# A change to a kernel

A Trainium2 kernel in Tile. Each change is traced through the code before it is run; then its result is given, and at the end why.

## The reference

~~~python
import numpy as np
import jax
import jax.numpy as jnp
def _softmax(x, axis=-1):
    return jax.nn.softmax(x, axis=axis)
def _gelu(x):
    return jax.nn.gelu(x, approximate=True)
def _silu(x):
    return jax.nn.silu(x)
def _sigmoid(x):
    return jax.nn.sigmoid(x)
def _layernorm(x, axis=-1, eps=1e-05):
    m = jnp.mean(x, axis=axis, keepdims=True)
    v = jnp.var(x, axis=axis, keepdims=True)
    return (x - m) / jnp.sqrt(v + eps)
def _scatter_add(tgt, idx, src, axis=0):
    return tgt.at[idx].add(src)
def _segment_sum(src, seg, n):
    return jax.ops.segment_sum(src, seg, n)
kernel_name = 'mk_cond_resid_d1_seqx_r2_26c2ff'
def setup_inputs(seed: int=0):
    np.random.seed(seed)
    _w = jnp.asarray
    def _rec_inputs():
        import jax
        import jax.numpy as jnp
        _rk = jax.random.key(seed)
        x = -0.000125 + 0.9999 * jax.random.normal(jax.random.fold_in(_rk, 1), (32, 512, 512), jnp.float32)
        _lenS = 512 - jax.random.randint(jax.random.fold_in(_rk, 7), (32,), 0, max(1, 512 // 4) + 1, jnp.int32)
        _lenS2 = 512 - jax.random.randint(jax.random.fold_in(_rk, 8), (32,), 0, max(1, 512 // 4) + 1, jnp.int32)
        cond_1024 = -0.00493535 + 1.00056 * jax.random.normal(jax.random.fold_in(_rk, 11), (32, 512), jnp.float32)
        return (x, cond_1024)
    x, cond_1024 = _rec_inputs()
    def _L0_cond_setup():
        import jax, jax.numpy as jnp
        import numpy as np
        import math
        N, T, D, H = (64, 256, 512, 512)
        def lstm_forward(x, h0, Wx, Wh, b):
            Hd = h0.shape[1]
            xW = jnp.einsum('ntd,dg->ntg', x, Wx) + b
            c0 = jnp.zeros_like(h0)
            def step(carry, xw_t):
                prev_h, prev_c = carry
                a = xw_t + prev_h @ Wh
                i = jax.nn.sigmoid(a[:, :Hd])
                f = jax.nn.sigmoid(a[:, Hd:2 * Hd])
                o = jax.nn.sigmoid(a[:, 2 * Hd:3 * Hd])
                g = jnp.tanh(a[:, 3 * Hd:])
                next_c = f * prev_c + i * g
                next_h = o * jnp.tanh(next_c)
                return ((next_h, next_c), next_h)
            (_, _), hs = jax.lax.scan(step, (h0, c0), jnp.swapaxes(xW, 0, 1))
            return jnp.swapaxes(hs, 0, 1)
        key = jax.random.key(seed)
        k1, k2, k3, k4 = jax.random.split(key, 4)
        x = jax.random.normal(k1, (N, T, D), dtype=jnp.float32)
        h0 = jax.random.normal(k2, (N, H), dtype=jnp.float32)
        Wx = jax.random.normal(k3, (D, 4 * H), dtype=jnp.float32) / math.sqrt(D)
        Wh = jax.random.normal(k4, (H, 4 * H), dtype=jnp.float32) / math.sqrt(H)
        b = jnp.zeros((4 * H,), dtype=jnp.float32)
        return {'x': x, 'h0': h0, 'Wx': Wx, 'Wh': Wh, 'b': b}
    _L0_cond_all = _L0_cond_setup()
    _L0_cond_in = {k: v for k, v in _L0_cond_all.items() if k in ('Wx', 'Wh', 'b')}
    del _L0_cond_all
    return {'x': x, 'cond_1024': cond_1024, 'L0_cond_Wx': _L0_cond_in['Wx'], 'L0_cond_Wh': _L0_cond_in['Wh'], 'L0_cond_b': _L0_cond_in['b']}
def reference(x, cond_1024, L0_cond_Wx, L0_cond_Wh, L0_cond_b):
    import jax
    import jax.numpy as jnp
    def _L0_cond_ref(x, h0, Wx, Wh, b):
        import jax, jax.numpy as jnp
        import numpy as np
        import math
        N, T, D, H = (64, 256, 512, 512)
        def lstm_forward(x, h0, Wx, Wh, b):
            Hd = h0.shape[1]
            xW = jnp.einsum('ntd,dg->ntg', x, Wx) + b
            c0 = jnp.zeros_like(h0)
            def step(carry, xw_t):
                prev_h, prev_c = carry
                a = xw_t + prev_h @ Wh
                i = jax.nn.sigmoid(a[:, :Hd])
                f = jax.nn.sigmoid(a[:, Hd:2 * Hd])
                o = jax.nn.sigmoid(a[:, 2 * Hd:3 * Hd])
                g = jnp.tanh(a[:, 3 * Hd:])
                next_c = f * prev_c + i * g
                next_h = o * jnp.tanh(next_c)
                return ((next_h, next_c), next_h)
            (_, _), hs = jax.lax.scan(step, (h0, c0), jnp.swapaxes(xW, 0, 1))
            return jnp.swapaxes(hs, 0, 1)
        return lstm_forward(x, h0, Wx, Wh, b)
    x = x + _L0_cond_ref(x, cond_1024, L0_cond_Wx, L0_cond_Wh, L0_cond_b)
    return x
_drawn_inputs = setup_inputs
def setup_inputs(seed=0):
    import zlib
    import numpy as np
    out = dict(_drawn_inputs(seed))
    spreads = {'L0_cond_b': (0.0, 0.1)}
    factors = {}
    for name, (base, spread) in spreads.items():
        noise = np.random.default_rng([zlib.crc32(name.encode()), seed]).standard_normal(out[name].shape)
        drawn = base * np.exp(spread * noise) if base else spread * noise
        out[name] = jnp.asarray(drawn.astype(out[name].dtype))
    for name, factor in factors.items():
        out[name] = (out[name] * factor).astype(out[name].dtype)
    return out
~~~

## The kernel

This version passes the check below.

~~~python
from contextlib import ExitStack
import concourse.bass as bass
import concourse.tile as tile
from concourse import mybir
from concourse._compat import with_exitstack
F32 = mybir.dt.float32
AF = mybir.ActivationFunctionType
PSUM = bass.MemoryType.PSUM
DRAM = bass.MemoryType.DRAM
P = 128
B = 32
T = 512
NJ = 4
G = 4
TC = 8
NCHUNK = T // TC
H = P // 2
W = G * P
HW = G * H
HEAD = 20
GS = 24
NG = 20
TAIL = T - HEAD - NG * GS
R = 20
TAU = (1, 0, 2)
NS = NG * R
KEPT = 5
PARKED = 14
SEEDED = (7, *range(11, T))
AHEAD = 28
STREAM0 = HEAD + GS - AHEAD
END = HEAD + GS * NG - AHEAD
SPLIT = END + 2
LATE = (454, 456, 458, 460, 462, 470, 471)
FIRST = 7
HEAD_PLAINS = ((14, 15), (6, 16), (5, 17), (18, 19), (8, 11), (12,), (13,), (10,), (9,))
HEAD_STREAM = (0, 0, 0, 0, 0, 0, 36, 36, 60, 60, 60, 60, 64, 60, 64, 60)
AHEAD_OF_CELL = {8: 4}
V_DIRECT = (0, 2, 6, 9, 18, 19)
V_FIRST = (1,)
V_NEXT = (3,)
V_STEPS = ((4, 5, 7), (8, 10), (11, 12, 13, 14), (15, 16, 17))
V_ROOMS = (0, 1, 2, 3, 4, 5, 2, 1, 3, 0, 4, 5, 3, 2)
U_SUMS = {6: {3: 1, 5: -1}, 7: {1: 1, 6: 1}, 8: {2: 1, 3: -1}, 9: {2: 1, 7: -1}, 10: {0: 1, 1: -1}, 11: {0: 1, 4: -1}}
U_OF = [
    {2: -1, 4: 1}, {5: 1}, {4: 1, 5: -1}, {2: 1}, {2: 1, 5: -1},
    {8: 1}, {6: 1}, {0: -1, 5: 1}, {0: 1}, {1: -1, 5: 1},
    {10: 1}, {2: 1}, {9: 1}, {7: 1}, {8: 1},
    {10: 1}, {0: -1, 7: 1}, {0: 1}, {11: 1}, {9: 1, 11: 1},
]
V_SUMS = {8: {0: 1, 4: 1}, 9: {3: 1, 7: 1}, 10: {5: 1, 8: -1}, 11: {6: 1, 8: -1}, 12: {6: 1, 9: 1}, 13: {5: 1, 9: -1}}
V_OF = [
    {1: 1}, {9: 1}, {3: 1}, {1: 1, 13: 1}, {13: 1},
    {5: 1, 7: -1}, {5: 1}, {12: 1}, {2: 1, 12: 1}, {6: 1},
    {6: 1, 7: 1}, {2: 1, 11: 1}, {11: 1}, {8: 1}, {4: -1, 6: 1},
    {4: -1, 5: 1}, {10: 1}, {1: 1, 10: 1}, {2: 1}, {0: 1},
]
W_SUMS = {
    20: {6: -1, 13: 1}, 21: {1: 1, 7: -1}, 22: {12: -1, 9: 1}, 23: {1: 1, 4: -1}, 24: {16: 1, 20: 1},
    25: {3: 1, 23: 1}, 26: {14: 1, 22: 1}, 27: {15: 1, 24: 1}, 28: {9: 1, 21: 1},
}
W_OF = [
    {27: 1}, {17: 1, 24: 1}, {8: 1, 28: -1}, {10: -1, 28: 1},
    {13: 1, 26: 1}, {6: 1, 25: 1}, {11: 1, 13: 1, 22: 1}, {6: 1, 5: 1, 23: 1},
    {19: -1, 26: 1, 27: 1}, {0: 1, 25: 1}, {18: -1, 8: 1, 21: -1}, {1: 1, 2: 1},
]
BIAS_OF = {1: "b3", 3: "b1-b3", 8: "b2+b3", 11: "b2-b0", 13: "b0", 17: "b1-b0"}
ROW = ((1, 0), (5, 0), (6, 1), (3, 1), (7, 2), (2, 2), (4, 3))
LEFT = {1: 0, 2: 1, 4: 2, 5: 3, 6: 4, 7: 5, 3: 6}
RIGHT = {1: 0, 5: 1, 3: 2, 6: 3, 2: 4, 7: 5, 4: 6}
FILL = 107.0
PROD = 4 * 108.0
PLAIN = 16 * 214.4
def cost_dve(cols):
    return 150 + 1.05 * cols
class Weighted:
    def __init__(self):
        self.exprs = {}
        for i, terms in W_SUMS.items():
            self.exprs[i] = dict(terms)
        for i, terms in enumerate(W_OF):
            self.exprs["out", i] = dict(terms)
        self.uses = {}
        for terms in self.exprs.values():
            for i in terms:
                self.uses[i] = self.uses.get(i, 0) + 1
@with_exitstack
def kernel_body(
    ctx: ExitStack,
    tc: tile.TileContext,
    x: bass.AP,
    xg: bass.AP,
    h0: bass.AP,
    wx: bass.AP,
    wh: bass.AP,
    bias: bass.AP,
    out: bass.AP,
):
    nc = tc.nc
    add, sub = nc.vector.tensor_add, nc.vector.tensor_sub
    const = ctx.enter_context(tc.tile_pool(name="const", bufs=1))
    work = ctx.enter_context(tc.tile_pool(name="work", bufs=1))
    dram = ctx.enter_context(tc.tile_pool(name="dram", bufs=1, space=DRAM))
    psum = ctx.enter_context(tc.tile_pool(name="psum", bufs=1, space=PSUM))
    xbank = [psum.tile([P, W], F32, name=f"xbank_{i}") for i in range(5)]
    bbank = psum.tile([P, W], F32, name="bbank")
    gbank = [psum.tile([P, W], F32, name=f"gbank_{i}") for i in range(2)]
    NC = 11
    r1 = const.tile([P, 8, 4, HW], F32, name="r1")
    cbuf = const.tile([P, NC, 4, HW], F32, name="cbuf")
    r2 = cbuf[:, 0:8]
    wh_sb = const.tile([P, NJ, NJ, W], F32, name="wh_sb")
    vring = const.tile([P, 3, 7, HW], F32, name="vring")
    ubuf = const.tile([P, 6, 7, P], F32, name="ubuf")
    xs0 = const.tile([P, 6, 8, P], F32, name="xs0")
    xs1 = r1[:, 0:6].rearrange("p a b c -> p (a b c)").rearrange("p (k s m) -> p k s m", k=6, s=8)
    xs = [xs0, xs1]
    xnat = const.tile([P, 3, TC, NJ, B], F32, name="xnat")
    seeds_own = const.tile([P, 2, W], F32, name="seeds_own")
    seeds = [r1[:, 6 + i // 2, i % 2 * 2 : i % 2 * 2 + 2].rearrange("p s c -> p (s c)") for i in range(4)]
    seeds += [seeds_own[:, i] for i in range(2)]
    bias_full = const.tile([P, W], F32, name="bias_full")
    xw = const.tile([P, 3, W], F32, name="xw")
    vdram = dram.tile([R + 3, P, 7, HW], F32, name="vdram")
    xwd = [dram.tile([6, P, NJ, W], F32, name=f"xwd_{i}") for i in range(2)]
    kept = dram.tile([HEAD - PARKED, P, W], F32, name="kept")
    spare = xnat[:, 2].rearrange("p t q b -> p (t q b)").rearrange("p (s c) -> p s c", s=4)
    def buf_of(i):
        return spare if i == NC else cbuf[:, i]
    def xslot(c):
        return 2 if c in (2, NCHUNK - 1) else c % 2
    def load_x(c, a=0, b=TC):
        nc.sync.dma_start(
            out=xnat[:, xslot(c), a:b].rearrange("p t q b -> p (t q b)"), in_=x[c][:, a * P : b * P]
        )
    def x_of(t):
        return xnat[:, xslot(t // TC), t % TC]
    x_early = seeds_own[:, 0].rearrange("p (t q b) -> p t q b", t=TC // 2, q=NJ)
    def x_plain(t):
        return x_early[:, t % 4] if T - 12 <= t < T - TC else x_of(t)
    late_weights = [False]
    late_r = xs0.rearrange("p k s m -> p k (s m)").rearrange("p k (s c) -> p k s c", s=4)
    def raw(blk):
        return (late_r if late_weights[0] and blk < 6 else r1)[:, blk]
    def plain_block(t, c, bank):
        ko, ki = divmod(c, 2)
        for j in range(NJ):
            w = raw(ko * 4 + j)
            dst = bank[j * B : (j + 1) * B]
            pieces = [(dst[:, 0:HW], w[:, 2 * ki + 1]), (dst[:, HW:W], w[:, 2 * ki])]
            for n, (d, m) in enumerate(pieces):
                nc.tensor.matmul(
                    d, x_of(t)[:, c], m, start=c == 0 and n == 0, stop=True, skip_group_check=True
                )
    def plain_part(t, c, q, n, bank):
        ko, ki = divmod(c, 2)
        a = q % 2 * P
        for j in range(NJ):
            nc.tensor.matmul(
                bank[j * B : (j + 1) * B, q * P : (q + n) * P],
                x_plain(t)[:, c],
                raw(ko * 4 + j)[:, 2 * ki + 1 - q // 2, a : a + n * P],
                start=c == 0 and q == 0,
                stop=True,
                skip_group_check=True,
            )
    def late_load(c, a, b):
        rows = wx[c].rearrange("p (j s c) -> p j s c", j=NJ, s=2)
        dst = late_r if a < 6 else r1
        return lambda: nc.sync.dma_start(
            out=dst[:, a:b, c % 2 * 2 : c % 2 * 2 + 2], in_=rows[:, a % 4 : a % 4 + b - a]
        )
    late_loads = [late_load(0, 0, 4), late_load(1, 0, 4), late_load(2, 4, 6), late_load(3, 4, 6)]
    late_loads += [lambda: nc.sync.dma_start(out=seeds_own[:, 0], in_=x[NCHUNK - 2][:, TC // 2 * P : TC * P])]
    late_loads += [late_load(2, 6, 8), late_load(3, 6, 8)]
    state = {}
    sring = [work.tile([P, 2, 4, H], F32, name=f"s_{i}") for i in range(2)]
    oring = [work.tile([P, 2, H], F32, name=f"o_{i}") for i in range(1)]
    prod = work.tile([P, 2, 2, H], F32, name="prod")
    tanh_c = work.tile([P, P], F32, name="tanh_c")
    hbuf = work.tile([P, P], F32, name="hbuf")
    htr = [work.tile([P, NJ, B], F32, name=f"ht_{i}") for i in range(2)]
    ocr = [work.tile([P, 2, NJ, B], F32, name=f"oc_{i}") for i in range(2)]
    x_last = vring[:, 0, 0, 0:P]
    h_init = htr[1]
    state["ht"] = h_init
    HALVES = [slice(0, H), slice(H, P)]
    PAIRS = [[xbank[0], xbank[1]], [gbank[0], gbank[1]]]
    def is_split(t):
        return t >= SPLIT
    def bank_of(t):
        if t < 9:
            g0, g1 = gbank
            return [g0, g1, xbank[3], xbank[4], xbank[0], g1, g0, g1, xbank[4]][t]
        return gbank[t % 2]
    def half_of(t, i):
        if is_split(t):
            return PAIRS[t % 2][i][:, 0:HW]
        return bank_of(t)[:, i * HW : (i + 1) * HW]
    def h_part(t):
        if is_split(t):
            order = [(i, k) for i, ks in ((0, (0, 1)), (1, (0,)), (0, (2, 3)), (1, (1, 2, 3))) for k in ks]
        else:
            order = [(None, k) for k in range(NJ)]
        for i, k in order:
            dst = bank_of(t) if i is None else half_of(t, i)
            for j in range(NJ):
                m = wh_sb[:, k, j] if i is None else wh_sb[:, k, j, i * HW : (i + 1) * HW]
                nc.tensor.matmul(
                    dst[j * B : (j + 1) * B], state["ht"][:, k], m, start=False, stop=True, skip_group_check=True
                )
    def cell(t):
        n, tt = divmod(t, TC)
        s, nxt = sring[t % 2], sring[(t + 1) % 2]
        o = oring[0]
        ht = htr[t % 2]
        by_gate = lambda a: a.rearrange("p (h g u) -> p h g u", g=G, u=H)
        for part in [(0,), (1,)] if is_split(t) else [(0, 1)]:
            i = slice(part[0], part[-1] + 1)
            units = slice(H * part[0], H * (part[-1] + 1))
            g = by_gate(half_of(t, part[0])) if is_split(t) else by_gate(bank_of(t))
            for n_, u in enumerate(part):
                nc.scalar.activation(s[:, u, 0:2], g[:, n_, 0:2], AF.Sigmoid)
                nc.scalar.activation(s[:, u, 2], g[:, n_, 3], AF.Tanh)
            nc.scalar.activation(o[:, i], g[:, :, 2], AF.Sigmoid)
            for u in part:
                nc.vector.tensor_mul(prod[:, u], s[:, u, 0:2], s[:, u, 2:4])
                add(nxt[:, u, 3], prod[:, u, 0], prod[:, u, 1])
            for u in part:
                nc.scalar.activation(tanh_c[:, HALVES[u]], nxt[:, u, 3], AF.Tanh)
            for u in part:
                nc.vector.tensor_mul(hbuf[:, HALVES[u]], o[:, u], tanh_c[:, HALVES[u]])
                if t < T - 1:
                    nc.vector.transpose(ht[:, 2 * u : 2 * u + 2].rearrange("p q b -> p (q b)"), hbuf[:, HALVES[u]])
            if t == T - 1:
                add(tanh_c[:, units], hbuf[:, units], x_last[:, units])
                nc.sync.dma_start(out=out[n][:, tt * P + units.start : tt * P + units.stop], in_=tanh_c[:, units])
        if t == T - 1:
            return
        state["ht"] = ht
        oc = ocr[t // 2 % 2]
        (nc.gpsimd if t < T - 8 else nc.vector).tensor_add(oc[:, tt % 2], x_of(t), ht)
        if tt % 2 == 1 or t == T - 2:
            m = tt % 2 + 1
            stores.append(
                lambda: nc.sync.dma_start(
                    out=out[n][:, (tt + 1 - m) * P : (tt + 1) * P],
                    in_=oc[:, 0:m].rearrange("p t q b -> p (t q b)"),
                )
            )
            if t == T - 2:
                stores.pop()()
    stores = []
    free_c = [*range(6), 8, 9, 10]
    last_x = []
    free_u = [2, 3, 4, 5, 0, 1]
    room = {"dve": 0.0}
    def take(pool):
        assert pool, "no buffer left"
        return pool.pop(0)
    def flat(a):
        return a.rearrange("p a b -> p (a b)")
    slots = {}
    class Group:
        def __init__(self, g):
            self.g = g
            self.w = Weighted()
            self.left = {i: dict(t) for i, t in self.w.exprs.items()}
            self.part = {}
            self.have = {}
            self.uses = dict(self.w.uses)
            self.users = {}
            for e, terms in self.w.exprs.items():
                for i in terms:
                    self.users.setdefault(i, []).append(e)
            self.u = {}
            self.u_uses = {}
            for terms in [*U_SUMS.values(), *U_OF]:
                for i in terms:
                    if i > 5:
                        self.u_uses[i] = self.u_uses.get(i, 0) + 1
            self.u_slot = {}
    groups = {}
    wqueue = []
    done_blocks = []
    def group(g):
        if g not in groups:
            groups[g] = Group(g)
        return groups[g]
    def c_of(i):
        return flat(buf_of(i))
    def ready(gr, src):
        for e in gr.users.get(src, ()):
            left = gr.left[e]
            avail = [i for i in left if i in gr.have]
            if e in gr.part or len(avail) >= 2:
                while avail:
                    if e not in gr.part:
                        a = next((i for i in avail if left[i] > 0), None)
                        if a is None or len(avail) < 2:
                            break
                        avail.remove(a)
                        b = avail.pop(0)
                        wqueue.append((gr, e, a, b, left.pop(b)))
                        left.pop(a)
                        gr.part[e] = True
                    else:
                        b = avail.pop(0)
                        wqueue.append((gr, e, None, b, left.pop(b)))
            if len(gr.w.exprs[e]) == 1:
                output(gr, e, gr.have[src], src)
    def output(gr, e, buf, src):
        done_blocks.append((gr, e[1], buf, src))
    def release(gr, i):
        gr.uses[i] -= 1
        if gr.uses[i] == 0:
            free_c.append(gr.have[i])
    def w_op():
        gr, e, a, b, sign = wqueue.pop(0)
        op = add if sign > 0 else sub
        bb = gr.have[b]
        if a is None:
            dst = src = gr.part[e]
        else:
            src = gr.have[a]
            if gr.uses[a] == 1:
                dst, gr.uses[a] = src, 0
            elif gr.uses[b] == 1:
                dst, gr.uses[b] = bb, 0
            else:
                dst = take(free_c)
            gr.part[e] = dst
            if gr.uses[a]:
                gr.uses[a] -= 1
        op(c_of(dst), c_of(src), c_of(bb))
        if gr.uses[b]:
            release(gr, b)
        room["dve"] -= cost_dve(1024)
        if not gr.left[e] and not any(q[0] is gr and q[1] == e for q in wqueue):
            if isinstance(e, tuple):
                output(gr, e, dst, None)
            else:
                gr.have[e] = dst
                ready(gr, e)
        store_blocks()
    def store_blocks():
        for gr, o, buf, src in done_blocks:
            mo, j = divmod(o, 4)
            tau = TAU.index(mo)
            nc.sync.dma_start(
                out=xwd[gr.g % 2][2 * tau : 2 * tau + 2, :, j].rearrange("m p c -> p m c"),
                in_=buf_of(buf).rearrange("p (m n) c -> p m (n c)", m=2),
            )
            if src is None:
                free_c.append(buf)
            else:
                release(gr, src)
            gr.stored = getattr(gr, "stored", 0) + 1
        done_blocks.clear()
    def u_block(gr, i):
        if i < 6:
            return flat(xs[gr.g % 2][:, i, 1:8])
        return flat(ubuf[:, gr.u[i]])
    def u_op(gr, terms):
        (a, sa), (b, sb) = sorted(terms.items(), key=lambda v: -v[1])
        dst = take(free_u)
        (add if sb > 0 else sub)(flat(ubuf[:, dst]), u_block(gr, a), u_block(gr, b))
        room["dve"] -= cost_dve(896)
        for i in (a, b):
            if i > 5:
                gr.u_uses[i] -= 1
                if gr.u_uses[i] == 0:
                    free_u.append(gr.u[i])
        return dst
    u_made = [0]
    def make_sum(gr, i):
        if i > 5 and i not in gr.u:
            for k in U_SUMS[i]:
                make_sum(gr, k)
            gr.u[i] = u_op(gr, U_SUMS[i])
    def make_u(slot):
        while u_made[0] <= min(slot, NS - 1):
            gr = group(u_made[0] // R)
            s = u_made[0] % R
            terms = U_OF[s]
            for i in terms:
                make_sum(gr, i)
            gr.u_slot[s] = u_op(gr, terms) if len(terms) > 1 else None
            u_made[0] += 1
    def left_of(gr, s, r):
        if gr.u_slot[s] is not None:
            return ubuf[:, gr.u_slot[s], LEFT[r]]
        (i,) = U_OF[s]
        if i < 6:
            return xs[gr.g % 2][:, i, 1 + LEFT[r]]
        return ubuf[:, gr.u[i], LEFT[r]]
    def left_done(gr, s):
        if gr.u_slot[s] is not None:
            free_u.append(gr.u_slot[s])
        else:
            (i,) = U_OF[s]
            if i > 5:
                gr.u_uses[i] -= 1
                if gr.u_uses[i] == 0:
                    free_u.append(gr.u[i])
    def load_group(g):
        nc.sync.dma_start(
            out=xs[g % 2][:, :, 0:4],
            in_=xg[g].rearrange("p (k s m) -> p k s m", k=6, s=4),
        )
    def pair_sum(g, i):
        z = xs[g % 2]
        a21, a11, a12, a22, s1, s2, s3, s4 = (z[:, :, n] for n in range(8))
        if i == 0:
            add(s1, a21, a22)
        elif i == 1:
            sub(s2, s1, a11)
        elif i == 2:
            sub(s3, a11, a21)
        else:
            sub(s4, a12, s2)
        room["dve"] -= cost_dve(768)
    items = []
    for row in range(NS + 3):
        for r, back in ROW:
            if 0 <= row - back < NS:
                items.append((row, row - back, r))
    pos = [0]
    finished = []
    wait_at_end = [False]
    def emit_matmuls(n):
        while n > 0 and pos[0] < 4 * len(items):
            i, q = divmod(pos[0], 4)
            row, slot, r = items[i]
            gr, s = group(slot // R), slot % R
            xb = xbank[slot % 5]
            if q == 0 and any(f in finished for f in needs(slot, r)):
                if wait_at_end[0]:
                    return
                evacuate()
            if r == 2:
                dst = bbank[:, slot % 2 * HW : (slot % 2 + 1) * HW]
            elif r in (5, 3):
                dst = xb[:, HW:W]
            else:
                dst = xb[:, 0:HW]
            start = q == 0 and (r == 2 or (r == 1 and s not in BIAS_OF))
            size = 4 if q == 0 and n >= 4 else 2
            cols = slice(q * HW // 4, (q + size) * HW // 4)
            for j in range(4):
                nc.tensor.matmul(
                    dst[j * B : (j + 1) * B, cols],
                    left_of(gr, s, r)[:, j * B : (j + 1) * B],
                    vring[:, row % 3, RIGHT[r], cols],
                    start=start,
                    stop=True,
                    skip_group_check=True,
                )
            pos[0] += size
            n -= size
            if pos[0] % 4 == 0:
                finished.append((slot, r))
                if r == 4:
                    left_done(gr, s)
    def needs(slot, r):
        if r == 1:
            return ((slot - 5, 4),)
        if r == 2:
            return ((slot - 2, 2),)
        return {5: (), 6: ((slot, 5),), 3: ((slot, 5),), 7: ((slot, 3),), 4: ((slot, 7),)}[r]
    seeded = [0]
    def seed_banks(n):
        last = (pos[0] + n - 1) // 4
        for i in range(seeded[0], min(last + 1, len(items))):
            row, slot, r = items[i]
            if r == 1 and slot % R in BIAS_OF:
                nc.scalar.copy(xbank[slot % 5], seed_tile[BIAS_OF[slot % R]])
        seeded[0] = max(seeded[0], last + 1)
    def u_ahead(n):
        last = min((pos[0] + n - 1) // 4, len(items) - 1)
        if last >= 0:
            make_u(max(items[i][1] for i in range(max(0, last - 7), last + 1)))
    def evacuate():
        for slot, r in finished:
            gr, s = group(slot // R), slot % R
            xb = xbank[slot % 5]
            if r == 5:
                gr.have[s, "c"] = take(free_c)
                t = buf_of(gr.have[s, "c"])
                nc.scalar.copy(t[:, 0:4:3], xb.rearrange("p (n c) -> p n c", n=2))
                continue
            if r in (1, 6):
                continue
            t = buf_of(gr.have[s, "c"])
            if r == 2:
                add(t[:, 0], bbank[:, slot % 2 * HW : (slot % 2 + 1) * HW], t[:, 0])
                room["dve"] -= cost_dve(256)
            elif r == 3:
                nc.scalar.copy(t[:, 1], xb[:, 0:HW])
                add(t[:, 1], xb[:, HW:W], t[:, 1])
                room["dve"] -= cost_dve(256)
            elif r == 7:
                add(t[:, 3], xb[:, 0:HW], t[:, 3])
                room["dve"] -= cost_dve(256)
            else:
                nc.scalar.copy(t[:, 2], xb[:, 0:HW])
                gr.have[s] = gr.have.pop((s, "c"))
                ready(gr, s)
        finished.clear()
    v_loaded = [0]
    def load_v(row):
        rr = row % R
        cut = min(2 * rr + 2, 7)
        parts = []
        if row < NS:
            parts.append((rr, 0, cut))
        if row >= R and cut < 7:
            parts.append((rr + R, cut, 7))
        for n, a, b in parts:
            nc.sync.dma_start(out=vring[:, row % 3, a:b], in_=vdram[n, :, a:b])
    def load_v_ahead():
        row = items[min(pos[0] // 4, len(items) - 1)][0]
        while v_loaded[0] <= min(row + 2, NS + 2):
            load_v(v_loaded[0])
            v_loaded[0] += 1
    def load_xw(t):
        dst = xw[:, t % 3]
        if t < HEAD:
            nc.sync.dma_start(out=dst, in_=kept[t - PARKED])
            return
        g, n = divmod(t - HEAD, GS)
        assert getattr(group(g), "stored", 0) >= 4 * (n // 8 + 1), (t, group(g).__dict__.get("stored"))
        m, q = divmod(n, 4)
        for j in range(NJ):
            nc.sync.dma_start(out=dst[j * B : (j + 1) * B], in_=xwd[g % 2][m, q * B : (q + 1) * B, j])
    xw_late = {}
    def seed_step(t):
        src = xw_late[t] if t in xw_late else xw[:, t % 3]
        if is_split(t):
            for i in range(2):
                nc.scalar.copy(half_of(t, i), src[:, i * HW : (i + 1) * HW])
        else:
            nc.scalar.copy(bank_of(t), src)
    vroom = [vring[:, i] for i in range(3)] + [
        ubuf[:, 2 * i : 2 * i + 2].rearrange("p a b c -> p (a b c)").rearrange("p (k c) -> p k c", k=7) for i in range(3)
    ]
    rooms = list(V_ROOMS)
    vt = {}
    def tail_sums(a, b):
        z, w = r1[:, a:b], r2[:, a:b]
        b12, b11, b22, b21 = (z[:, :, i] for i in range(4))
        t1, t2, t3, n4 = (w[:, :, i] for i in range(4))
        return [
            lambda: sub(t1, b12, b11),
            lambda: sub(t3, b22, b12),
            lambda: sub(t2, b22, t1),
            lambda: sub(n4, b21, t2),
        ]
    def v_parts(i):
        if i < 8:
            return r1[:, i, 1:4], r2[:, i, 0:3], r2[:, i, 3]
        return split_parts(vroom[vt[i]])
    def split_parts(v):
        return v[:, 0:5:2], v[:, 1:6:2], v[:, 6]
    def v_add(terms):
        (a, sa), (b, sb) = sorted(terms.items(), key=lambda v: -v[1])
        op = add if sb > 0 else sub
        dst = rooms.pop(0)
        if a > 7 and b > 7:
            op(flat(vroom[dst]), flat(vroom[vt[a]]), flat(vroom[vt[b]]))
        else:
            for d, pa, pb in zip(split_parts(vroom[dst]), v_parts(a), v_parts(b)):
                op(d, pa, pb)
        return dst
    def v_store(s, parts, whole=None):
        dma = lambda o, i: nc.sync.dma_start(out=o, in_=i)
        rows = vdram.rearrange("r p k c -> p r (k c)")
        def skewed(a, n):
            first = rows[:, s : s + 1, a * HW : (a + n) * HW]
            return bass.AP(
                tensor=first.tensor,
                offset=first.offset,
                ap=[first.ap[0], [P * 7 * HW + 2 * HW, 3], [1, n * HW]],
            )
        if whole is None:
            dma(skewed(0, 1), parts[0])
            dma(skewed(1, 1), parts[1])
        else:
            dma(skewed(0, 2), whole[:, 0:6].rearrange("p (d k) c -> p d (k c)", d=3))
        dma(vdram[s + 3, :, 6], parts[2])
    def v_sum(i):
        if i > 7 and i not in vt:
            for k in V_SUMS[i]:
                v_sum(k)
            vt[i] = v_add(V_SUMS[i])
    def v_slot(s):
        terms = V_OF[s]
        for i in terms:
            v_sum(i)
        if len(terms) > 1:
            d = v_add(terms)
            v_stores.append(lambda: v_store(s, split_parts(vroom[d]), vroom[d]))
        else:
            (i,) = terms
            parts = v_parts(i)
            v_stores.append(lambda: v_store(s, parts, vroom[vt[i]] if i > 7 else None))
    v_stores = []
    def flush_v():
        for f in v_stores:
            f()
        v_stores.clear()
    names = ("b0", "b1-b0", "b2-b0", "b2+b3", "b3", "b1-b3")
    seed_tile = {n: seeds[i] for i, n in enumerate(names)}
    def load_seeds(pairs, queue):
        for i, j in pairs:
            queue.dma_start(out=seeds[i], in_=bias[j : j + 1].to_broadcast([P, W]))
    def split_seeds(of):
        for i in of:
            sub(seeds[i][:, HW:W], seeds[i][:, HW:W], seeds[i][:, 0:HW])
    def early_seeds():
        split_seeds((4, 5))
        sub(seeds[5], seeds[5], seeds[4])
    raw_seeds = [cbuf[:, 6 + i // 2, i % 2 * 2 : i % 2 * 2 + 2].rearrange("p s c -> p (s c)") for i in range(4)]
    def load_raw_seeds():
        for i in range(3):
            nc.sync.dma_start(out=raw_seeds[i], in_=bias[i : i + 1].to_broadcast([P, W]))
    def late_seeds():
        q = raw_seeds
        for v in q[0:3]:
            sub(v[:, HW:W], v[:, HW:W], v[:, 0:HW])
        add(q[3], q[2], seeds[4])
        sub(q[2], q[2], q[0])
        sub(q[1], q[1], q[0])
    def move_seeds():
        whole = lambda t: t.rearrange("p a s c -> p (a s c)")
        nc.sync.dma_start(out=whole(r1[:, 6:8]), in_=whole(cbuf[:, 6:8]))
    parks = [cbuf[:, 8 + i // 2, i % 2 * 2 : i % 2 * 2 + 2].rearrange("p s c -> p (s c)") for i in range(6)]
    park_banks = [xbank[1], xbank[2], bbank]
    kept_stores = []
    parked = []
    def park_bank(p):
        if p not in parked:
            parked.append(p)
        return park_banks[parked.index(p) % 3]
    def keep(p):
        if p not in SEEDED:
            add(bank_of(p), bank_of(p), bias_full)
            return
        if p < PARKED:
            add(xw[:, p % 3], park_bank(p), bias_full)
            return
        n = p - PARKED
        dst = parks[n % 6]
        add(dst, park_bank(p), bias_full)
        kept_stores.append(lambda: nc.sync.dma_start(out=kept[n], in_=dst))
    with tc.manual_schedule():
        nc.vector.memset(sring[0], 0.0)
        nc.vector.memset(tanh_c, 0.0)
        nc.scalar.activation(hbuf, tanh_c, AF.Sigmoid)
        load_x(0, 0, 5)
        for c in range(4):
            ko, ki = divmod(c, 2)
            nc.sync.dma_start(
                out=r1[:, 4 * ko : 4 * ko + 4, 2 * ki : 2 * ki + 2].rearrange("p j s c -> p j (s c)"),
                in_=wx[c].rearrange("p (j c) -> p j c", j=NJ),
            )
        load_x(0, 5, 8)
        for j in range(NJ):
            nc.sync.dma_start(
                out=bias_full[j * B : (j + 1) * B], in_=bias[j : j + 1].to_broadcast([B, W])
            )
        nc.sync.dma_start(out=h_init.rearrange("p q b -> p (q b)"), in_=h0)
        for k in range(NJ):
            nc.sync.dma_start(
                out=wh_sb[:, k].rearrange("p j c -> p (j c)"), in_=wh[:, k * NJ * W : (k + 1) * NJ * W]
            )
        load_x(1)
        load_x(2, 0, 4)
        for n in range(6):
            for j in range(NJ):
                nc.tensor.matmul(
                    xbank[1 + n % 2][j * B : (j + 1) * B],
                    tanh_c[:, 0:B],
                    tanh_c.unsqueeze(1).to_broadcast([P, 4, P]),
                    start=True,
                    stop=True,
                )
        for c in range(4):
            for t in range(KEPT):
                plain_block(t, c, bank_of(t))
        for c in range(4):
            plain_block(FIRST, c, park_bank(FIRST))
        for f in tail_sums(0, 4) + tail_sums(4, 8):
            f()
        for s in V_DIRECT + V_FIRST:
            v_slot(s)
        flush_v()
        for t in range(KEPT):
            add(bank_of(t), bank_of(t), bias_full)
            if t == 1:
                for s in V_NEXT:
                    v_slot(s)
                flush_v()
        keep(FIRST)
        jobs = {}
        for t, ss in enumerate(V_STEPS):
            jobs.setdefault(t, []).extend([lambda s=s: v_slot(s) for s in ss])
        jobs[1].append(lambda: v_sum(8))
        jobs[4] = [early_seeds]
        jobs[5] = [lambda i=i: pair_sum(0, i) for i in range(4)] + [lambda: u_ahead(28)]
        jobs[8] = [late_seeds, move_seeds, lambda: free_c.extend((6, 7))]
        dve_jobs = []
        HEAD_STEPS = STREAM0
        n_plain = 0
        group_loaded = 1
        s_done = {0: 4}
        v_ready = False
        plain_tail = []
        tail_banks = [xbank[2], xbank[3]]
        for p in range(TAIL):
            plain_tail += [(p, c, q) for c in range(4) for q in range(4)]
        late_halves = []
        for t in range(T):
            h_part(t)
            for f in stores + (kept_stores if t > 5 else []):
                f()
            stores.clear()
            if t > 5:
                kept_stores.clear()
            store_blocks()
            c, rest = divmod(t + 6, TC)
            if rest == 0 and 3 <= c < NCHUNK - 1:
                load_x(c)
            if t == 3 * TC + 2:
                free_c.append(NC)
            if t >= SPLIT - 16 and not last_x and NC in free_c:
                free_c.remove(NC)
                last_x.append(t)
            if last_x and t == last_x[0] + 3:
                load_x(NCHUNK - 1)
            assert last_x or t < SPLIT - 4
            if t == 9:
                load_x(2, 4, 8)
            if t == 3:
                load_seeds(((4, 3), (5, 1)), nc.sync)
                load_group(0)
            if t == 6:
                load_raw_seeds()
            if PARKED <= t + 3 < HEAD + NG * GS:
                load_xw(t + 3)
            if t < HEAD_STEPS:
                plain = [("plain", p) for p in (HEAD_PLAINS[t] if t < len(HEAD_PLAINS) else ())]
                n_plain += len(plain)
                left = HEAD_STREAM[t]
                chunks = []
                if t > 6:
                    chunks.append(("stream", AHEAD_OF_CELL.get(t, 24)))
                    left -= chunks[0][1]
                while plain or left:
                    if plain:
                        chunks.append(plain.pop(0))
                    m = min(left, 12)
                    if m:
                        chunks.append(("stream", m))
                        left -= m
                assert t < HEAD_STEPS - 1 or sum(HEAD_STREAM) == R * 7 * 4
                todo = jobs.pop(t, [])
                plains = sum(k == "plain" for k, _ in chunks)
                for i, (kind, m) in enumerate(chunks):
                    if kind == "plain":
                        bank = park_bank(m) if m in SEEDED else bank_of(m)
                        room["dve"] = 3000.0
                        for cc in range(4):
                            plain_block(m, cc, bank)
                        if i == 0:
                            cell(t)
                            if t + 1 in SEEDED:
                                seed_step(t + 1)
                        keep(m)
                        plains -= 1
                        for _ in range(-(-len(todo) // (plains + 1))):
                            todo.pop(0)()
                            flush_v()
                    else:
                        load_v_ahead()
                        u_ahead(m)
                        if i == 0:
                            room["dve"] = min(room["dve"], 1000.0) + PLAIN
                        evacuate()
                        if t >= 10 and dve_jobs:
                            dve_jobs.pop(0)()
                        u_ahead(m + 24)
                        while wqueue and (room["dve"] > 800 or len(free_c) < 3):
                            w_op()
                        seed_banks(m)
                        emit_matmuls(m)
                        room["dve"] += m * PROD / 4
                        if i == 0:
                            cell(t)
                            room["dve"] -= 2500.0
                            if t + 1 in SEEDED:
                                seed_step(t + 1)
                if t >= 3:
                    load_v_ahead()
                if t == 8:
                    assert not v_stores
                    load_group(1)
                    group_loaded = 2
                    dve_jobs += [lambda i=i: pair_sum(1, i) for i in range(4)]
                continue
            target, after = (
                max(0, min(R * 7 * 4 + (t + i - STREAM0) * R * 7 * 2 // GS * 2, 4 * len(items)) - pos[0]) for i in (1, 2)
            )
            n = target
            wait_at_end[0] = t >= END - 2
            room["dve"] = 3800.0 + min(0.0, room["dve"])
            evacuate()
            seed_banks(n)
            if t + 1 < T:
                seed_step(t + 1)
            load_v_ahead()
            u_ahead(after)
            g_now = items[min(pos[0] // 4, len(items) - 1)][0] // R
            if group_loaded < NG and pos[0] >= 28 * (R * (group_loaded - 1) + 4):
                load_group(group_loaded)
                s_done[group_loaded] = 0
                group_loaded += 1
            g = group_loaded - 1
            if s_done.get(g, 4) < 4 and pos[0] >= 28 * (R * (g - 1) + 9) and room["dve"] > 900:
                pair_sum(g, s_done[g])
                s_done[g] += 1
            while wqueue and room["dve"] > 1000:
                w_op()
            if t == SPLIT - 9:
                late_weights[0] = True
            if t in LATE:
                late_loads.pop(0)()
            emit_matmuls(n)
            load_v_ahead()
            kept_late = []
            due = 0 if t < END else max(0, 10 - n) if t < SPLIT else 5
            while due and plain_tail:
                p, c, q = plain_tail[0]
                m = 2 if due > 1 and q % 2 == 0 else 1
                plain_part(HEAD + NG * GS + p, c, q, m, tail_banks[p % 2])
                del plain_tail[:m]
                due -= m
                if c == 3 and q + m == 4:
                    kept_late.append(p)
            cell(t)
            for p in kept_late:
                if not late_halves:
                    late = buf_of(take(free_c))
                    late_halves += [late[:, 0:2], late[:, 2:4]]
                dst = late_halves.pop(0).rearrange("p s c -> p (s c)")
                xw_late[HEAD + NG * GS + p] = dst
                add(dst, tail_banks[p % 2], bias_full)
            if t == T - 8:
                nc.vector.transpose(x_last, x_of(T - 1).rearrange("p q b -> p (q b)"))
_INS = ["x", "x_grouped", "cond_1024", "L0_cond_Wx", "L0_cond_Wh", "L0_cond_b"]
def _laid_out(name, a):
    import numpy as _np
    if name == "x":
        a = a.reshape(B, NCHUNK, TC, NJ, NJ, B).transpose(1, 3, 5, 2, 4, 0).reshape(NCHUNK, P, TC * P)
    elif name == "x_grouped":
        a = a[:, HEAD : HEAD + NG * GS]
        a = a.reshape(B, NG, 3, 2, 4, NJ, 2, 2, B)[:, :, [TAU.index(m) for m in range(3)]]
        a = a.transpose(1, 5, 8, 2, 6, 3, 7, 4, 0)
        a = a.reshape(NG, P, 3, 2, 4, 4, B)[:, :, :, :, [2, 0, 1, 3]]
        a = a.reshape(NG, P, 6 * 4 * P)
    elif name == "cond_1024":
        a = a.reshape(B, NJ, NJ, B).transpose(1, 3, 2, 0).reshape(P, P)
    elif name == "L0_cond_Wx":
        a = a.reshape(NJ, NJ, B, G, NJ, 2, H).transpose(1, 0, 2, 4, 5, 3, 6)[:, :, :, :, ::-1].reshape(4, P, NJ * W)
    elif name == "L0_cond_Wh":
        a = a.reshape(NJ, NJ, B, G, NJ, 2, H).transpose(0, 2, 1, 4, 5, 3, 6).reshape(P, NJ * NJ * W)
    else:
        a = a.reshape(G, NJ, 2, H).transpose(1, 2, 0, 3).reshape(NJ, W)
    return _np.ascontiguousarray(a)
def kernel(**inputs):
    import numpy as _np
    import concourse.bacc as _bacc
    import concourse.tile as _tile
    from concourse import mybir as _mybir
    from concourse.bass_utils import run_bass_kernel_spmd as _run
    nc = _bacc.Bacc("TRN2", target_bir_lowering=False, num_devices=1)
    arrays, args = {}, []
    for name in _INS:
        a = _laid_out(name, _np.asarray(inputs["x" if name == "x_grouped" else name]))
        arrays[f"in_{name}_dram"] = a
        args.append(nc.dram_tensor(f"in_{name}_dram", a.shape, _mybir.dt.from_np(a.dtype), kind="ExternalInput").ap())
    args.append(nc.dram_tensor("out_0_dram", (NCHUNK, P, TC * P), F32, kind="ExternalOutput").ap())
    with _tile.TileContext(nc) as tc:
        kernel_body(tc, *args)
    r = _run(nc, [arrays], core_ids=[0])
    got = r.results[0]["out_0_dram"]
    got = got.reshape(NCHUNK, NJ, B, TC, NJ, B).transpose(5, 0, 3, 1, 4, 2).reshape(B, T, NJ * P)
    got = _np.ascontiguousarray(got)
    last = r.results[0]["out_0_dram"][-1, :, (TC - 1) * P :]
    got[:, -1] = last.reshape(NJ, B, NJ * B).transpose(1, 0, 2).reshape(B, NJ * P)
    return got
~~~

## The check

Each version is built for the chip and then run in the instruction-level simulator with its race detector on. The run must end, and the outputs must be finite and agree with the reference within bounds. A version can fail by a data race, a semaphore race, a deadlock, NaN or inf, wrong values, a read of memory that it has not written, or a refusal by the build. The simulator fills memory that was never written with NaN and refuses most reads of bytes that still belong to an earlier tile. Tile gives a tile its slot at its first write; tiles of one tag take their slots in the order in which the code first writes them, while other ready work may be reordered; a deadlock over slots is found when the kernel is built.

## Change 1, to the kernel above

~~~diff
--- before.py
+++ after.py
@@ -125,8 +125,24 @@
     xwd = [dram.tile([6, P, NJ, W], F32, name=f"xwd_{i}") for i in range(2)]
     kept = dram.tile([HEAD - PARKED, P, W], F32, name="kept")
     spare = xnat[:, 2].rearrange("p t q b -> p (t q b)").rearrange("p (s c) -> p s c", s=4)
+    EXTRA = {NC + 1: 3, NC + 2: 5, NC + 3: 1, NC + 4: 2}
+    extra_from = {NC + 1: (7, 0), NC + 2: (10, 5), NC + 3: (13, 0), NC + 4: (13, 15)}
+    lent = []
+    retired = []
     def buf_of(i):
+        if i in EXTRA:
+            return xs0[:, EXTRA[i]].rearrange("p s m -> p (s m)").rearrange("p (s c) -> p s c", s=4)
         return spare if i == NC else cbuf[:, i]
+    def lend():
+        for i, (made, row) in extra_from.items():
+            if i not in lent and u_made[0] >= made and pos[0] >= 28 * row:
+                lent.append(i)
+                free_c.append(i)
+    def retire():
+        for i in lent:
+            if i in free_c:
+                free_c.remove(i)
+                retired.append(i)
     def xslot(c):
         return 2 if c in (2, NCHUNK - 1) else c % 2
     def load_x(c, a=0, b=TC):
@@ -403,10 +419,10 @@
                 gr.u_uses[i] -= 1
                 if gr.u_uses[i] == 0:
                     free_u.append(gr.u[i])
-    def load_group(g):
+    def load_group(g, a=0, b=6):
         nc.sync.dma_start(
-            out=xs[g % 2][:, :, 0:4],
-            in_=xg[g].rearrange("p (k s m) -> p k s m", k=6, s=4),
+            out=xs[g % 2][:, a:b, 0:4],
+            in_=xg[g].rearrange("p (k s m) -> p k s m", k=6, s=4)[:, a:b],
         )
     def pair_sum(g, i):
         z = xs[g % 2]
@@ -508,6 +524,13 @@
                 ready(gr, s)
         finished.clear()
     v_loaded = [0]
+    def raw_wx(s, d):
+        (i,) = V_OF[s]
+        ko, j = divmod(i, 4)
+        ki, h = divmod(1 + d, 2)
+        return wx[2 * ko + ki].rearrange("p (j s c) -> p j s c", j=NJ, s=2)[:, j, h]
+    def store_raw(s, d):
+        nc.sync.dma_start(out=vdram[s + d, :, 2 * d], in_=raw_wx(s, d))
     def load_v(row):
         rr = row % R
         cut = min(2 * rr + 2, 7)
@@ -517,7 +540,16 @@
         if row >= R and cut < 7:
             parts.append((rr + R, cut, 7))
         for n, a, b in parts:
-            nc.sync.dma_start(out=vring[:, row % 3, a:b], in_=vdram[n, :, a:b])
+            while a < b:
+                s, e = n - a // 2, b
+                if row < 2 * R and a in (0, 2, 4) and s in V_DIRECT:
+                    nc.sync.dma_start(out=vring[:, row % 3, a], in_=raw_wx(s, a // 2))
+                    a += 1
+                    continue
+                if row < 2 * R:
+                    e = next((k for k in (2, 4) if a < k < b and n - k // 2 in V_DIRECT), b)
+                nc.sync.dma_start(out=vring[:, row % 3, a:e], in_=vdram[n, :, a:e])
+                a = e
     def load_v_ahead():
         row = items[min(pos[0] // 4, len(items) - 1)][0]
         while v_loaded[0] <= min(row + 2, NS + 2):
@@ -583,7 +615,6 @@
                 ap=[first.ap[0], [P * 7 * HW + 2 * HW, 3], [1, n * HW]],
             )
         if whole is None:
-            dma(skewed(0, 1), parts[0])
             dma(skewed(1, 1), parts[1])
         else:
             dma(skewed(0, 2), whole[:, 0:6].rearrange("p (d k) c -> p d (k c)", d=3))
@@ -632,8 +663,8 @@
         sub(q[2], q[2], q[0])
         sub(q[1], q[1], q[0])
     def move_seeds():
-        whole = lambda t: t.rearrange("p a s c -> p (a s c)")
-        nc.sync.dma_start(out=whole(r1[:, 6:8]), in_=whole(cbuf[:, 6:8]))
+        for i in (6, 7):
+            nc.scalar.copy(flat(r1[:, i]), flat(cbuf[:, i]))
     parks = [cbuf[:, 8 + i // 2, i % 2 * 2 : i % 2 * 2 + 2].rearrange("p s c -> p (s c)") for i in range(6)]
     park_banks = [xbank[1], xbank[2], bbank]
     kept_stores = []
@@ -722,10 +753,10 @@
         late_halves = []
         for t in range(T):
             h_part(t)
-            for f in stores + (kept_stores if t > 5 else []):
+            for f in stores + (kept_stores if t > 3 else []):
                 f()
             stores.clear()
-            if t > 5:
+            if t > 3:
                 kept_stores.clear()
             store_blocks()
             c, rest = divmod(t + 6, TC)
@@ -739,12 +770,17 @@
             if last_x and t == last_x[0] + 3:
                 load_x(NCHUNK - 1)
             assert last_x or t < SPLIT - 4
-            if t == 9:
+            if t == 12:
                 load_x(2, 4, 8)
+            if 9 <= t < 12:
+                load_group(1, 2 * t - 18, 2 * t - 16)
+            if HEAD - 2 <= t < HEAD - 2 + 3 * len(V_DIRECT):
+                s, d = divmod(t - HEAD + 2, 3)
+                store_raw(V_DIRECT[s], d)
             if t == 3:
                 load_seeds(((4, 3), (5, 1)), nc.sync)
                 load_group(0)
-            if t == 6:
+            if t == 5:
                 load_raw_seeds()
             if PARKED <= t + 3 < HEAD + NG * GS:
                 load_xw(t + 3)
@@ -787,10 +823,10 @@
                         if i == 0:
                             room["dve"] = min(room["dve"], 1000.0) + PLAIN
                         evacuate()
-                        if t >= 10 and dve_jobs:
+                        if i < 2 and dve_jobs:
                             dve_jobs.pop(0)()
                         u_ahead(m + 24)
-                        while wqueue and (room["dve"] > 800 or len(free_c) < 3):
+                        while print("Q",t, i, m, int(room["dve"]), len(free_c), len(wqueue)) or wqueue and (room["dve"] > 800 or len(free_c) < 3):
                             w_op()
                         seed_banks(m)
                         emit_matmuls(m)
@@ -802,9 +838,9 @@
                                 seed_step(t + 1)
                 if t >= 3:
                     load_v_ahead()
-                if t == 8:
+                lend()
+                if t == 11:
                     assert not v_stores
-                    load_group(1)
                     group_loaded = 2
                     dve_jobs += [lambda i=i: pair_sum(1, i) for i in range(4)]
                 continue
@@ -812,6 +848,9 @@
                 max(0, min(R * 7 * 4 + (t + i - STREAM0) * R * 7 * 2 // GS * 2, 4 * len(items)) - pos[0]) for i in (1, 2)
             )
             n = target
+            retire()
+            if t == HEAD_STEPS:
+                room["dve"] = max(room["dve"], -1500.0)
             wait_at_end[0] = t >= END - 2
             room["dve"] = 3800.0 + min(0.0, room["dve"])
             evacuate()
@@ -821,7 +860,7 @@
             load_v_ahead()
             u_ahead(after)
             g_now = items[min(pos[0] // 4, len(items) - 1)][0] // R
-            if group_loaded < NG and pos[0] >= 28 * (R * (group_loaded - 1) + 4):
+            if group_loaded < NG and pos[0] >= 28 * (R * (group_loaded - 1) + 4) and len(retired) == len(lent):
                 load_group(group_loaded)
                 s_done[group_loaded] = 0
                 group_loaded += 1
~~~

### Trace

1. Hunks in order.
- `EXTRA`, `lend`, `retire`: blocks 3, 5, 1, 2 of `xs0` become product buffers 12 to 15.
- `load_group(g, a, b)`: partial loads of the six x blocks.
- `raw_wx`, `store_raw`, `load_v`: columns 0, 2 and 4 of direct V slots come from `wx`.
- `v_store`: drops `skewed(0, 1)`.
- `move_seeds`: two ScalarE copies replace one DMA.
- `kept_stores` from t=4; `load_x(2, 4, 8)` at 12; group 1 loads at 9 to 11; raw seeds at 5; `store_raw` at 18 to 35.
- A `print` in the w loop; `i < 2` for `dve_jobs`; `lend()`; group 1 bookkeeping at t=11.
- `retire()`, a room clamp at t=16, and a new condition on `load_group`.

2. `raw_wx` indices. `r1[:, 4*ko+j, 2*ki+h]` was loaded from `wx[2*ko+ki]`, part (j, h). Old part d was `r1[:, i, 1+d]`, so ki, h = divmod(1+d, 2), which the new code uses. V_OF for slots 0, 2, 6, 9, 18, 19 is single {1}, {3}, {5}, {6}, {2}, {0}, so the unpack `(i,)` holds. Source and destination are [128, 256] F32 without a cast, legal for the sync queue, DRAM to DRAM included. Does another slot lose its columns? Other one-term slots (1, 4, 7, 12, 13, 16) use i > 7 and go through `whole`. Two-term slots also pass `whole`. The dropped store concerned exactly V_DIRECT.

3. `load_v` by hand. Row 0: columns 0:2; slot 0 is direct, so column 0 is raw and column 1 is read from DRAM, written by `skewed(1, 1)`. Row 2: columns 0:6; 0 raw (slot 2); a=1 gives e=4 because slot 0 is direct at k=4; 4 raw; 5:6 read. Row 20: first part n=0, columns 0:2; second n=20, columns 2:7: column 2 slot 19 raw, 3:4 read, column 4 slot 18 raw, 5:7 read. Row 21's second part starts at column 4, slot 19, raw. No unwritten even column is read for rows below 40.

4. From row 40 on, every column is read from `vdram`; is it filled? Six slots times three is 18 stores at t=18 to 35, to `vdram[s+d, :, 2*d]`, the same places the skewed store used. Row 38 starts at item 257, pos 1028. At t=35 the target is 560 + (20*280//24)*2 = 1026, still row 37, so row 39 is the furthest loaded. Row 40 is loaded in t=36 after the matmuls. All stores precede it in program order, and the DRAM tile carries the dependency. The Trainium skill's DMA page says a shared queue alone does not order dependent DMAs; the generated wait on the tracked tile does.

5. Group 1 loads. `xs1` is `r1[:, 0:6]`. The last `plain_block` on the raw weights there is step 9's at t=8; V work ends at t=3. Pieces 0:2, 2:4, 4:6 at t=9, 10, 11 cover the tile. `dve_jobs` gets four sums after t=11; t=12 has chunks 24, 12, 12, 12, 4, so i=0 and 1 pop two, and t=13 two more. Slot 20 begins at pos 524; at t=14 the furthest look-ahead is item (500+23)//4 = 130, row 19. Slot 20's operand is thus made in t=15, after the sums.

6. Seeds. `load_raw_seeds` at t=5 overwrites `cbuf` 6 and 7, last read by V sums and stores issued by t=3. `late_seeds` at t=8 fills the fourth half. The copies into `r1` 6, 7 follow the last plain block in code, and are [128, 1024] SBUF to SBUF, legal on ScalarE. Buffers 6, 7 enter `free_c` afterwards. The parks for 14 to 19 are complete by t=3 and stored at t=4, before the first product at t=6. `load_x(2, 4, 8)` at t=12 precedes its first reader, step 20.

7. Lent blocks: may one still be an operand? Block 3 feeds sums 6 and 8, made by slots 6 and 5; made >= 7 closes it. Block 5 is last summed at slot 9 and read directly by slot 1, whose last matmul is in row 4; pos 140 is item 35, row 6. Block 1 feeds slot 9, sum 10 and sum 7, the last made for slot 12; made >= 13 suffices. Block 2 feeds sum 9 at slot 12 and is direct in slots 3 and 11; slot 11 ends in row 14, and pos 420 is item 105, row 16. Shapes: 8*128 = 1024 = 4*256, so every use of `buf_of` has its shape.

8. Return of the blocks. `retire` takes free ones out before evacuation each step from t=16, and `load_group(2)` waits for all. Group 2's first operand is made near t=35, and four sums go one per step, so the load must come by about t=31. Group 0's last product is evacuated about t=18 (pos 608). Each steady step costs about 1046 for evacuation, 590 for U and 160 for pair sums out of 3800, leaving roughly 1.6 w ops. A backlog of about ten ends near t=25, in time. Could group 1 take a lent buffer freed within a step? `take` pops the front and frees append, so only with a nearly empty pool; the exact pool was not simulated here.

9. Are xw blocks stored in time? The assert counts outputs and does not name them. Outputs 9, 11, 2, 3 can finish before 4 to 7, yet step 20's load at t=17 needs 4 to 7. Output 4 needs slot 14, whose last product ends at pos 496 and is evacuated at the start of t=15. Then sum 26 and output 4 must be popped by the end of t=16. The extra buffers make the `len(free_c) < 3` push rarer, so the backlog could grow. But each head step gives about 3430 plus 6480 less 2500, less about 4200 of evacuation and U work, so some 2.6 ops per step from t=8; about 18 are due by then. The t=16 clamp leaves at least 2300 before evacuation. The margin is narrow but appears sufficient.

10. The `print` returns None, so the loop condition is unchanged. Its text has no effect on the instructions.

11. Weighing. Address and order checks close: the raw columns by identical indices, the lent blocks by their made and row thresholds. The riskiest new access is the product write into `xs0`, closed by `u_made[0] >= made and pos[0] >= 28 * row` and, at the end, by `len(retired) == len(lent)`. What remains is the tightness of the buffer pool and of the store schedule: a late output would give an unwritten read or a failed assertion. A pass is forecast, with that reserve.

Verdict before the run: it passes the check (chance of passing: 71 in 100).

### Result

The version produced NaN or inf.

~~~text
NonfiniteError: xwd_0_85 has 16384 nan elements, 100%
~~~

## Trying a fix

Step 9 names the gap, though it judges the margin sufficient: 16384 is one 32 x 512 `load_xw` read, and `xwd_0` is most likely still group 0's. Likely output 4 was late. The repair empties `wqueue` at t=15, before `retire`, and makes `load_xw` first work towards its named outputs.

~~~diff
--- before.py
+++ after.py
@@ -373,4 +373,5 @@
                 release(gr, src)
             gr.stored = getattr(gr, "stored", 0) + 1
+            gr.named = getattr(gr, "named", set()) | {o}
         done_blocks.clear()
     def u_block(gr, i):
@@ -562,4 +563,7 @@
             return
         g, n = divmod(t - HEAD, GS)
+        need = {4 * TAU[n // 8] + j for j in range(NJ)}
+        while wqueue and not need <= getattr(group(g), "named", set()):
+            w_op()
         assert getattr(group(g), "stored", 0) >= 4 * (n // 8 + 1), (t, group(g).__dict__.get("stored"))
         m, q = divmod(n, 4)
@@ -827,5 +831,5 @@
                             dve_jobs.pop(0)()
                         u_ahead(m + 24)
-                        while print("Q",t, i, m, int(room["dve"]), len(free_c), len(wqueue)) or wqueue and (room["dve"] > 800 or len(free_c) < 3):
+                        while print("Q",t, i, m, int(room["dve"]), len(free_c), len(wqueue)) or wqueue and (room["dve"] > 800 or len(free_c) < 3 or t == HEAD_STEPS - 1):
                             w_op()
                         seed_banks(m)
~~~

Outputs 4 to 7 need no slot after 14, whose last product ends at pos 468, in t=14. Emptying the queue at t=15 therefore stores all four before t=17, and the loop in `load_xw` covers later groups. Draining frees buffers, but an earlier `retire` leaves 11. A lent buffer held by slot 20 could delay `load_group(2)` to about t=27, still before group 2 is needed. A hidden fault beyond t=17 remains possible. Chance of passing: 77 in 100.

The patched version passed the check.

The run confirms that the patched version passes; it was not run on a chip. By the code, emptying `wqueue` at t=15 is enough for steps 20 to 27, giving up the `room["dve"]` pacing there. Output 1, needed from step 28 on, waits for slot 17, which is evacuated only at t=16. No run separates the emptying from the `load_xw` loop. "the loop in `load_xw` covers later groups" is too strong: `while wqueue and not need` also stops on an empty queue, and the assertion still counts stores without naming them. That assertion remains to be mended.

## Why change 1 failed

A load is safe only when its own four outputs are stored; `TAU = (1, 0, 2)` names which third that is. Outputs 11, 9, 7, 5, 2 and 3 need no slot past 10, so they can meet the count while output 4 waits. Steps 20 to 35 are open to this. Before the change only the schedule protected them.

A chip would be affected too: by the code, the load precedes the store and reads stale DRAM.

The trace in hindsight. Step 9 reached the place and went wrong: it closed on "some 2.6 ops per step" and a margin that "appears sufficient". Its count of 18 operations up to output 4 is right, but the supply was averaged. The estimate left out group 1's four pair sums, at `cost_dve(768)` = 956.4 each, which the changed code takes at t=12 and t=13. It also ignored the cap `min(room["dve"], 1000.0)`, which discards unused room above 1000 at each head step that starts with a stream chunk. It also misplaced slot 14: that slot's last product is in row 17, which ends at pos 468, not 496, so it is evacuated within t=14 and not at the start of t=15.

Step 9 tested only step 20. Step 28, loaded at t=25, needs outputs 0 to 3. Output 1 waits for slot 17, and a count of eight can be met by other outputs. Replaying `wqueue` chunk by chunk against the loads for n = 0 to 15 would have shown which block was missing.

Step 8 likewise left the pool unsimulated. It passed over slot 20 of group 1, whose buffer is taken at t=15, before `retire` first runs, so a lent buffer at the front of the pool could go to it without the pool being nearly empty. The message does not point to this, and the patched version was built and passed.

To carry over. When a change alters buffer supply or the pacing of a work queue, check that each load's own blocks have been stored, by replaying the queue to every deadline or by a guard that names the blocks; a guard that only counts stores does not show it unless the count takes in all of them.
